# A change to a kernel

A Trainium2 kernel in raw Bass. Each change is traced through the code before it is run; then its result is given, and at the end why.

## The inputs

From the reference program:

~~~python
kernel_name = 'mk_prb_d1_jaxref_r4_c64dc7'
_drawn_inputs = setup_inputs
def setup_inputs(seed: int=0):
    np.random.seed(seed)
    _w = jnp.asarray
    def _L0_attn_setup():
        import jax, jax.numpy as jnp
        import numpy as np
        DIM = 256
        EPS = 1e-05
        def _layernorm(x, w, b):
            mu = jnp.mean(x, axis=-1, keepdims=True)
            var = jnp.mean(jnp.square(x - mu), axis=-1, keepdims=True)
            return (x - mu) * jax.lax.rsqrt(var + EPS) * w + b
        key = jax.random.key(seed)
        ks = jax.random.split(key, 7)
        C = DIM
        x = jax.random.normal(ks[0], (4, 1024, C), dtype=jnp.float32)
        norm_w = jnp.ones((C,), dtype=jnp.float32)
        norm_b = jnp.zeros((C,), dtype=jnp.float32)
        s = 1.0 / np.sqrt(C)
        qkv_w = jax.random.uniform(ks[1], (3 * C, C), dtype=jnp.float32, minval=-s, maxval=s)
        qkv_b = jax.random.uniform(ks[2], (3 * C,), dtype=jnp.float32, minval=-s, maxval=s)
        proj_w = jax.random.uniform(ks[3], (C, C), dtype=jnp.float32, minval=-s, maxval=s)
        proj_b = jax.random.uniform(ks[4], (C,), dtype=jnp.float32, minval=-s, maxval=s)
        return {'x': x, 'norm_w': norm_w, 'norm_b': norm_b, 'qkv_w': qkv_w, 'qkv_b': qkv_b, 'proj_w': proj_w, 'proj_b': proj_b}
    _L0_attn_in = _L0_attn_setup()
    def _L0_ffn_setup():
        import jax, jax.numpy as jnp
        import numpy as np
        B, S, D, H, E = (8, 512, 256, 1024, 16)
        key = jax.random.key(seed)
        ks = jax.random.split(key, 4)
        sd = 1.0 / np.sqrt(D).astype(np.float32)
        sh = 1.0 / np.sqrt(H).astype(np.float32)
        return {'x': jax.random.normal(ks[0], (B, S, D), jnp.float32), 'Wg': jax.random.normal(ks[1], (D, E), jnp.float32) * sd, 'bg': jnp.zeros((E,), jnp.float32), 'W1': jax.random.normal(ks[2], (E, D, H), jnp.float32) * sd, 'b1': jnp.zeros((E, H), jnp.float32), 'W2': jax.random.normal(ks[3], (E, H, D), jnp.float32) * sh, 'b2': jnp.zeros((E, D), jnp.float32)}
    _L0_ffn_in = _L0_ffn_setup()
    _d = {'L0_attn_x': _L0_attn_in['x'], 'L0_attn_norm_w': _L0_attn_in['norm_w'], 'L0_attn_norm_b': _L0_attn_in['norm_b'], 'L0_attn_qkv_w': _L0_attn_in['qkv_w'], 'L0_attn_qkv_b': _L0_attn_in['qkv_b'], 'L0_attn_proj_w': _L0_attn_in['proj_w'], 'L0_attn_proj_b': _L0_attn_in['proj_b'], 'L0_ffn_Wg': _L0_ffn_in['Wg'], 'L0_ffn_bg': _L0_ffn_in['bg'], 'L0_ffn_W1': _L0_ffn_in['W1'], 'L0_ffn_b1': _L0_ffn_in['b1'], 'L0_ffn_W2': _L0_ffn_in['W2'], 'L0_ffn_b2': _L0_ffn_in['b2']}
    _x0 = _d['L0_attn_x']
    _d['L0_attn_x'] = jax.random.normal(jax.random.fold_in(jax.random.key(seed), 1), (4, 2048, 256), dtype=_x0.dtype)
    del _x0
    return _d
def setup_inputs(seed=0):
    import zlib
    import numpy as np
    out = dict(_drawn_inputs(seed))
    spreads = {'L0_attn_norm_w': (1.0, 0.2),
     'L0_attn_norm_b': (0.0, 0.1),
     'L0_ffn_bg': (0.0, 0.8),
     'L0_ffn_b1': (0.0, 0.8),
     'L0_ffn_b2': (0.0, 2.0)}
    factors = {'L0_attn_proj_b': 50.537, 'L0_ffn_Wg': 6.164, 'L0_ffn_W1': 7.359, 'L0_ffn_W2': 6.08}
    for name, (base, spread) in spreads.items():
        noise = np.random.default_rng([zlib.crc32(name.encode()), seed]).standard_normal(out[name].shape)
        drawn = base * np.exp(spread * noise) if base else spread * noise
        out[name] = jnp.asarray(drawn.astype(out[name].dtype))
    for name, factor in factors.items():
        out[name] = (out[name] * factor).astype(out[name].dtype)
    return out
~~~

## The kernel

This version passes the check below. Parts that the changes do not touch are left out, as marked.

~~~python
from contextlib import ExitStack
import concourse.bass as bass
from concourse import mybir
from concourse.alu_op_type import AluOpType as ALU
ACT = mybir.ActivationFunctionType
F32 = mybir.dt.float32
F32R = mybir.dt.float32r
U32 = mybir.dt.uint32
AX = mybir.AxisListType.X
P = 128
NB = 4
T = 2048
# ... lines 13 to 18 stand in the diff
HC = H // P
NTOK = NB * T
CAP = -(-NTOK // E)
S = CAP // P
EPS = 1e-5
ZW = C + 2
SKIP = 2.0 * NTOK
PIECES = 4
HALVES = (slice(0, J // 2), slice(J // 2, J))
WARM_UP = 20
META = 4
def program(nc, x, norm_w, norm_b, qkv_w, qkv_b, proj_w, proj_b, Wg, bg, W1, b1, W2, b2, out):
# ... lines 31 to 38 stand in the diff
        def sem(name):
            return ctx.enter_context(nc.semaphore(name))
        def two(name, shape, dt=F32, stack=None):
            return [sb(f"{name}{q}", shape, dt, stack) for q in range(2)]
        bank = [ctx.enter_context(nc.psum_tensor(f"bank{n}", [P, 512], F32)) for n in range(8)]
        tr_ps, g_ps, lg_ps, o_ps = bank[0:2], bank[2:4], bank[4:6], bank[6:8]
        h_ps, y_ps, xt_ps = bank[0:4], bank[4:6], bank[6:8]
        def out_bank(k):
            return (o_ps + g_ps)[k % 4]
        ident = sb("ident", [P, P])
# ... lines 49 to 55 stand in the diff
        qkvb = sb("qkvb", [P, 6])
        bp = sb("bp", [P, C])
        AT = sb("AT", [P, KC, C + 1])
        Acol = sb("Acol", [P, KC])
        Alast = sb("Alast", [P, 1])
        Bm = sb("Bm", [P, KC, C])
        Blast = sb("Blast", [P, C])
        Bsum = sb("Bsum", [P, C])
        wg = sb("wg", [P, KC, E])
# ... lines 65 to 67 left out
        G = sb("G", [P, KC, C + 1])
        Tm = sb("Tm", [P, KC, C])
        Tlast = sb("Tlast", [P, C])
# ... lines 71 to 76 left out
        ones_r = sb("ones_r", [2, P], F32R)
        st = sb("st", [P, J, 6])
        s1 = sb("s1", [P, 8, J])
        stds = two("stds", [P, 2, J])
        var2 = two("var2", [P, 2, J])
        mean = two("mean", [P, J])
        rstd = two("rstd", [P, 2, J])
# ... lines 84 to 97 stand in the diff
        raw = ctx.enter_context(ExitStack())
        zT = sb("zT", [P, KC, T], stack=raw)
        raw.close()
        w1 = sb("w1", [P, KC, H])
        w2 = sb("w2", [P, HC, C])
        b2b = two("b2b", [P, C])
        rec = sb("rec", [P, E * S * META])
# ... lines 105 to 111 left out
        zT_hi = [sb("zT_hi0", [P, KC, T], F32R, early)]
        zT_lo = [sb("zT_lo0", [P, KC, T], F32R, early)]
        xs = two("xs", [P, J, C], stack=early)
        z = two("z", [P, J, ZW], stack=early)
        zT_hi.append(sb("zT_hi1", [P, KC, T], F32R, early))
        setup = ctx.enter_context(ExitStack())
        zeros = sb("zeros", [P, E * CAP * META // P], stack=setup)
        wqkv = sb("wqkv", [P, 6, ZW], stack=setup)
# ... lines 120 to 122 left out
        nb_ = sb("nb", [P, C], stack=setup)
        setup.close()
        zT_lo.append(sb("zT_lo1", [P, KC, T], F32R, early))
        osb = [t[:, :, 0:C] for t in z]
# ... lines 127 to 146 left out
        x_loaded = [[sem(f"x_loaded{q}{h}") for h in range(2)] for q in range(2)]
# ... lines 148 to 157 left out
        dve_chain = sem("dve_chain")
# ... lines 159 to 168 left out
        logits_done = sem("logits_done")
        shifted_ready = sem("shifted_ready")
        exp_ready = sem("exp_ready")
        count_ready = sem("count_ready")
        prefix_done = sem("prefix_done")
        chain_done = sem("chain_done")
        chain_saved = sem("chain_saved")
        meta_ready = sem("meta_ready")
# ... lines 177 to 179 left out
        factors_ready = sem("factors_ready")
        o_done = sem("o_done")
        o_summed = sem("o_summed")
        o_stored = [sem(f"o_stored{q}") for q in range(2)]
# ... lines 184 to 199 left out
        res_stored = [sem(f"res_stored{q}") for q in range(2)]
        def weight_piece(q, n):
            if n < 2:
                return w1[:, n, :], w1_hi[q][:, n, :], w1_lo[q][:, n, :]
            ks = slice((n - 2) * HC // 2, (n - 1) * HC // 2)
            return w2[:, ks, :], w2_hi[q][:, ks, :], w2_lo[q][:, ks, :]
        block = ctx.enter_context(nc.Block())
# ... lines 207 to 213 stand in the diff
            with nc.allow_non_contiguous_dma(reason="768 bias values, one by one on their partitions"):
                sp.dma_start(qkvb[:], qkv_b.rearrange("(k p) -> p k", p=P)).then_inc(fold_w_loaded, 16)
            sp.dma_start(wp[:], proj_w.rearrange("(k p) c -> p k c", p=P)).then_inc(proj_w_loaded, 16)
            load_x(0, 0)
            sp.dma_start(b1rows[:], b1.rearrange("e (k p) -> (e k) p", p=P)).then_inc(b1_loaded, 16)
            load_x(0, 1)
            sp.dma_start(wg[:], Wg.rearrange("(k p) e -> p k e", p=P)).then_inc(router_w_loaded, 16)
            sp.dma_start(bgb[:], bg.rearrange("(a e) -> a e", a=1).to_broadcast([P, E])).then_inc(router_w_loaded, 16)
            sp.dma_start(bp[:], proj_b.rearrange("(a c) -> a c", a=1).to_broadcast([P, C])).then_inc(router_w_loaded, 16)
            for h in range(2):
                load_x(1, h)
            sp.wait_ge(consts_made, 1)
            sp.dma_start(table.rearrange("(p r) m -> p (r m)", p=P), zeros[:]).then_inc(table_zeroed, 16)
            def load_weights(e):
                sp.dma_start(w1[:], W1[bass.ds(e, 1)].rearrange("a (k p) h -> p (a k) h", p=P)).then_inc(w1_loaded, 16)
                sp.dma_start(w2[:], W2[bass.ds(e, 1)].rearrange("a (k p) c -> p (a k) c", p=P)).then_inc(w2_loaded, 16)
            def load_bias(e, q):
                sp.dma_start(b2b[q][:], b2[bass.ds(e, 1)].to_broadcast([P, C])).then_inc(b2_loaded[q], 16)
            load_bias(0, 0)
# ... lines 233 to 244 stand in the diff
            sp.wait_ge(w_lo_ready, PIECES)
            load_weights(1)
            with sp.Fori(1, E // 2) as i:
                for q in range(2):
                    sp.wait_ge(w_lo_ready, PIECES * 2 * i + PIECES * q)
                    load_weights(2 * i + q)
                    sp.wait_ge(res_ready, 2 * i - 1 + q)
                    load_bias(2 * i + q, q)
            for q in range(2):
                sp.wait_ge(res_stored[q], E // 2 * S * 16)
        @block.gpsimd
        def _(pool):
            nc.gpsimd.memset(zeros[:], 0.0).then_inc(consts_made, 1)
            nc.gpsimd.memset(ones[:], 1.0).then_inc(consts_made, 1)
            nc.gpsimd.memset(scan_mask[:], 1.0).then_inc(consts_made, 1)
            nc.gpsimd.memset(z[0][:, :, C:ZW], 1.0).then_inc(consts_made, 1)
# ... lines 261 to 267 stand in the diff
                                    pattern=[[-1, P]], channel_multiplier=1).then_inc(consts_made, 1)
            nc.gpsimd.affine_select(out=tri[:], in_=ones[:], compare_op=ALU.is_gt, fill=0.0, base=0,
                                    pattern=[[1, P]], channel_multiplier=-1).then_inc(consts_made, 1)
# ... lines 271 to 278 stand in the diff
                        oob_is_err=False).then_inc(meta_scattered[b % 2], 16)
            for q in range(2):
                nc.gpsimd.memset(xg[q][:], 0.0).then_inc(idx_copied, 1)
            pool.wait_ge(rec_loaded, 16)
            slots = rec[:].rearrange("p (n m) -> p n m", m=META)
            nc.gpsimd.tensor_scalar(idf[:, 0, :], slots[:, :, 0], 0.0, SKIP, ALU.is_equal, ALU.mult).then_inc(ids_ready, 1)
            nc.gpsimd.tensor_scalar(idf[:, 1, :], slots[:, :, 0], 1.0, None, ALU.subtract).then_inc(ids_ready, 1)
            pool.wait_ge(ids_ready, 2)
            nc.gpsimd.tensor_tensor(idf[:, 2, :], idf[:, 0, :], idf[:, 1, :], ALU.add).then_inc(ids_ready, 1)
# ... lines 288 to 292 left out
            def wait_for(semaphore, value, gates=0):
                pool.wait_ge(gate_passed, gates + passed[0])
                pool.wait_ge(semaphore, value)
                nc.gpsimd.tensor_tensor(gate[:], ones[:, 0:2], ones[:, 0:2], ALU.add).then_inc(gate_passed, 1)
                passed[0] += 1
            def take_index(to, e, base, gates):
                copied[0] += 1
                nc.gpsimd.tensor_copy(to[:], ids[:, bass.ds(e * S, S)]).then_inc(idx_copied, 1)
                wait_for(idx_copied, base + copied[0], gates)
            def gather_x(e, q, base=0, gates=0):
                take_index(idx_x[q], e, base, gates)
                for s in range(S):
                    nc.gpsimd.indirect_dma_start(
                        out=xg[q][:, s, :], out_offset=None, in_=xrows,
                        in_offset=bass.IndirectOffsetOnAxis(ap=idx_x[q][:, s:s + 1], axis=0),
                        bounds_check=NTOK - 1, oob_is_err=False).then_inc(xg_loaded[q], 16)
            def gather_res(e, q, base=0, gates=0):
                take_index(idx_o[q], e, base, gates)
                for s in range(S):
                    nc.gpsimd.indirect_dma_start(
                        out=res[q][:, s, :], out_offset=None, in_=orows,
                        in_offset=bass.IndirectOffsetOnAxis(ap=idx_o[q][:, s:s + 1], axis=0),
                        bounds_check=NTOK - 1, oob_is_err=False).then_inc(res_loaded[q], 16)
            def scatter(q):
                for s in range(S):
                    nc.gpsimd.indirect_dma_start(
                        out=orows, out_offset=bass.IndirectOffsetOnAxis(ap=idx_o[q][:, s:s + 1], axis=0),
# ... lines 320 to 323 left out
            pool.wait_ge(o_summed, NB * PAIRS + 1)
            for q in range(2):
                pool.wait_ge(o_stored[q], NB // 2 * 32 + 1)
# ... lines 327 to 331 left out
            with pool.Fori(0, E // 2 - 1) as i:
                base, gates = 4 * i, 10 * i
                for q in range(2):
                    e = 2 * i + q
                    wait_for(xn_ready, e + 1, gates)
                    gather_x(e + 2, q, base, gates)
# ... lines 338 to 340 left out
                    gather_res(e + 2, q, base, gates)
# ... lines 342 to 345 left out
        def _(pe):
            mm = nc.tensor.matmul
            pe.wait_ge(consts_made, 10)
            for _ in range(WARM_UP):
                mm(bank[7][:, 0:P], tri[:], ones[:], start=True, stop=True)
# ... lines 351 to 358 left out
            for kc in range(KC):
                for oc in range(KC):
                    mm(bank[2 + kc][:, 0:C + 1], wqkv[:, KC + oc, kc * P:(kc + 1) * P], wqkv[:, oc, 0:C + 1],
                       start=(oc == 0), stop=(oc == KC - 1))
            for mc in range(KC):
                for oc in range(KC):
                    mm(bank[4][:, mc:mc + 1], wqkv[:, oc, mc * P:(mc + 1) * P], wqkv[:, KC + oc, C:C + 1],
                       start=(oc == 0), stop=(oc == KC - 1))
            for oc in range(KC):
                mm(bank[4][:, KC:KC + 1], wqkv[:, oc, C:C + 1].to_broadcast([P, P]), wqkv[:, KC + oc, C:C + 1],
                   start=(oc == 0), stop=(oc == KC - 1))
            pe.wait_ge(setup_act, 3)
            for kc in range(KC):
                for oc in range(KC):
                    mm(bank[5][:, kc * C:(kc + 1) * C], wqkv[:, 2 * KC + oc, kc * P:(kc + 1) * P], wpT[:, oc, :],
                       start=(oc == 0), stop=(oc == KC - 1))
            for oc in range(KC):
                last = mm(bank[6][:, 0:C], wqkv[:, 2 * KC + oc, C:C + 1].to_broadcast([P, P]), wpT[:, oc, :],
                          start=(oc == 0), stop=(oc == KC - 1))
            last.then_inc(setup_pe, 1)
            pe.wait_ge(setup_act, 10)
            pe.wait_ge(router_w_loaded, 48)
            def transposes(q, k):
                for u in range(2):
                    for c in range(KC):
                        last = nc.tensor.transpose(tr_ps[k % 2][:, (c * 2 + u) * P:(c * 2 + u + 1) * P],
                                                   z[q][:, 2 * k + u, c * P:(c + 1) * P], ident[:])
                last.then_inc(tr_done, 1)
            def gram(q, k):
                for u in range(2):
                    j = 2 * k + u
                    for c in range(KC):
                        last = mm(g_ps[c][:, c * P:C + 1], z[q][:, j, c * P:(c + 1) * P], z[q][:, j, c * P:C + 1],
# ... lines 392 to 409 stand in the diff
            def chain_t(pa, pb, b):
                pe.wait_ge(chain_saved, 3 * b + 1)
                for c in range(KC):
                    for k in range(KC):
                        mm(pa[:, c * C:(c + 1) * C], G[:, k, c * P:(c + 1) * P], Bm[:, k, :],
                           start=(k == 0), stop=(k == KC - 1))
                for k in range(KC):
                    last = mm(pb[:, 0:C], G[:, k, C:C + 1].to_broadcast([P, P]), Bm[:, k, :],
                              start=(k == 0), stop=(k == KC - 1))
                last.then_inc(chain_done, 1)
            def chain_m(pa, pb, b):
                pe.wait_ge(chain_saved, 3 * b + 2)
                for c in range(KC):
                    for k in range(KC):
                        mm(pa[:, c * C:(c + 1) * C], AT[:, k, c * P:(c + 1) * P], Tm[:, k, :],
                           start=(k == 0), stop=(k == KC - 1))
                for k in range(KC):
                    last = mm(pb[:, 0:C], AT[:, k, C:C + 1].to_broadcast([P, P]), Tm[:, k, :],
                              start=(k == 0), stop=(k == KC - 1))
                last.then_inc(chain_done, 1)
            def out_pair(b, q, k):
                for u in range(2):
                    j = 2 * k + u
                    y = out_bank(k)[:, u * C:(u + 1) * C]
                    rows = slice(j * P, (j + 1) * P)
                    for c in range(KC):
                        mm(y, zT_hi[q][:, c, rows], M_hi[q][:, c, :], start=(c == 0), stop=False)
                        mm(y, zT_hi[q][:, c, rows], M_lo[q][:, c, :], start=False, stop=False)
                        mm(y, zT_lo[q][:, c, rows], M_hi[q][:, c, :], start=False, stop=False)
                    if k == 0 and u == 0:
                        pe.wait_ge(c_ready, b + 1)
                    last = mm(y, ones_r[:], c_parts[q][:], start=False, stop=True)
                last.then_inc(o_done, 1)
            with pe.Fori(0, NB // 2) as i:
                for q in range(2):
                    b = 2 * i + q
                    pe.wait_ge(z_ready[q], PAIRS * i + 1)
                    if q == 1:
                        pe.wait_ge(zT_hi_ready, PAIRS * b - 1)
                    transposes(q, 0)
                    for k in range(PAIRS):
                        if k + 1 < PAIRS:
                            pe.wait_ge(z_ready[q], PAIRS * i + k + 2)
                            if q == 1 or k >= 1:
                                pe.wait_ge(zT_hi_ready, PAIRS * b + k)
                            transposes(q, k + 1)
                        if k == 0:
                            pe.wait_ge(g_saved, b + 1)
                            if q == 0:
# ... lines 459 to 473 stand in the diff
                for k in range(PAIRS):
                    if k == 2:
                        pe.wait_ge(g_saved, 2 * i + 3)
                    if k >= 4:
                        pe.wait_ge(o_summed, PAIRS * 2 * i + k - 2)
                    out_pair(2 * i, 0, k)
# ... lines 480 to 487 stand in the diff
                        chain_m(tr_ps[0], tr_ps[1], 2 * i + 1)
                pe.wait_ge(chain_saved, 6 * i + 6)
                pe.wait_ge(zT_lo_ready, PAIRS * (2 * i + 3))
                for k in range(PAIRS):
                    pe.wait_ge(o_summed, PAIRS * (2 * i + 1) + k - 2)
                    out_pair(2 * i + 1, 1, k)
            def xn_transposes(e, q):
                pe.wait_ge(xn_ready, e + 1)
                for c in range(KC):
                    for s in range(S):
                        last = nc.tensor.transpose(xt_ps[c][:, s * P:(s + 1) * P],
                                                   xn[q][:, s, c * P:(c + 1) * P], ident[:])
                    last.then_inc(xt_done, 1)
            def expert(i, q, last_one=False):
# ... lines 502 to 504 left out
                for n in range(HC):
                    if n >= 4:
                        pe.wait_ge(h_hi_ready, HC * e + n - 3)
                    cols = slice(n * P, (n + 1) * P)
                    for c in range(KC):
                        mm(h_ps[n % 4][:], w1_hi[q][:, c, cols], xnT_hi[:, c, :], start=(c == 0), stop=False)
                        mm(h_ps[n % 4][:], w1_hi[q][:, c, cols], xnT_lo[:, c, :], start=False, stop=False)
                        last = mm(h_ps[n % 4][:], w1_lo[q][:, c, cols], xnT_hi[:, c, :], start=False, stop=(c == KC - 1))
                    last.then_inc(h_done, 1)
# ... lines 514 to 516 left out
                for s in range(S):
                    if s % 2 == 0:
                        pe.wait_ge(y_free, 2 * e + s // 2 + 1)
                    rows = slice(s * P, (s + 1) * P)
                    y = y_ps[s // 2][:, s % 2 * C:(s % 2 + 1) * C]
                    for n in range(HC):
                        if s == 0:
                            pe.wait_ge(h_lo_ready, HC * e + n + 3)
                        mm(y, hT_hi[:, n, rows], w2_hi[q][:, n, :], start=(n == 0), stop=False)
                        mm(y, hT_hi[:, n, rows], w2_lo[q][:, n, :], start=False, stop=False)
                        last = mm(y, hT_lo[:, n, rows], w2_hi[q][:, n, :], start=False, stop=(n == HC - 1))
                    if s % 2 == 1:
                        last.then_inc(y_done, 1)
            pe.wait_ge(o_summed, NB * PAIRS + 1)
# ... lines 531 to 537 left out
        def _(act):
            act.wait_ge(consts_made, 10)
            nc.scalar.activation(root1[:], ones[:, 0:1], ACT.Sqrt)
            nc.scalar.activation(ones_r[:], ones[0:2, :], ACT.Copy).then_inc(setup_act, 1)
# ... lines 542 to 544 left out
            def roots(q, n, js):
                act.wait_ge(var_ready, n)
                nc.scalar.activation(stds[q][:, :, js], var2[q][:, :, js], ACT.Sqrt).then_inc(std_ready, 1)
            roots(0, 1, HALVES[0])
# ... lines 549 to 554 left out
            nc.scalar.activation(Bsum[:], bank[6][:, 0:C], ACT.Copy, scale=float(T)).then_inc(setup_act, 1)
            nc.scalar.activation(Blast[:], bank[6][:, 0:C], ACT.Copy).then_inc(setup_act, 1)
            nc.scalar.activation(Bm[:].rearrange("p k c -> p (k c)"), bank[5][:], ACT.Copy).then_inc(setup_act, 1)
            def add_xn(q, k):
                for u in range(2):
                    j = 2 * k + u
                    last = nc.scalar.activation(xs[q][:, j, :], xs[q][:, j, :], ACT.Identity,
                                                bias=nmr[q][:, j:j + 1], scale=rp1[q][:, j:j + 1])
                last.then_inc(xr_ready, 1)
            def save_zT(q, b, k):
                act.wait_ge(tr_done, PAIRS * b + k + 1)
                act.wait_ge(zT_lo_ready, PAIRS * b + k + 1)
                columns = slice(2 * k * P, (2 * k + 2) * P)
# ... lines 568 to 575 stand in the diff
                for k in range(PAIRS):
                    if k == 2:
                        roots(0, 3 * i + 2, HALVES[1])
# ... lines 579 to 593 stand in the diff
                    add_xn(1, k)
                with act.If(i < NB // 2 - 1):
                    roots(0, 3 * i + 4, HALVES[0])
            for q in range(2):
                act.wait_ge(meta_scattered[q], NB // 2 * J * 16)
            act.dma_start(rec[:].rearrange("p (e m) -> p e m", e=E),
                          table.rearrange("(e p s) m -> p e (s m)", e=E, s=S)).then_inc(rec_loaded, 16)
# ... lines 601 to 610 left out
            def hidden(e):
                for n in range(HC):
                    act.wait_ge(h_done, HC * e + n + 1)
                    act.wait_ge(h_lo_ready, HC * e + n + 1)
                    bias = b1T[:, bass.ds(e * HC + n, 1)]
                    nc.scalar.activation(relu[n % 2][:], h_ps[n % 4][:], ACT.Relu, bias=bias)
                    nc.scalar.activation(hT_hi[:, n, :], h_ps[n % 4][:], ACT.Relu, bias=bias).then_inc(h_hi_ready, 1)
            act.wait_ge(o_done, PAIRS * (NB - 1))
            round_weights(0, 0, range(PIECES))
            round_xnT(0)
            for q in range(2):
                act.wait_ge(o_stored[q], NB // 2 * 32 + 1)
# ... lines 623 to 632 left out
        def _(dve):
            v = nc.vector
            at = [0]
            start = [0]
            chain = [dve_chain]
            def link(op):
                op.then_inc(chain[0], 1)
                at[0] += 1
# ... lines 641 to 647 stand in the diff
            link(v.memset(wqkv[:, :, C:ZW], 0.0))
            v.memset(total[0][:], 0.0)
            v.tensor_tensor(wqkv[:, :, C], dots[:], qkvb[:], ALU.add).then_inc(setup_dve, 1)
            v.memset(s1[:, 6, :], 0.0).then_inc(g_saved, 1)
            v.memset(s1[:, 7, :], 0.0).then_inc(o_summed, 1)
            v.memset(r1[:, 5, :], 0.0).then_inc(zT_lo_ready, PAIRS)
            for q in range(2):
                v.memset(r1[:, 6 + q, :], 0.0).then_inc(o_stored[q], 1)
            dve.wait_ge(consts_made, 10)
            dve.wait_ge(router_w_loaded, 48)
            def stats(i, q, h):
                dve.wait_ge(x_loaded[q][h], 16 * i + 16)
                for j in range(h * J // 2, (h + 1) * J // 2):
                    last = v.bn_stats(st[:, j, :], xs[q][:, j, :])
                link(last)
            def variances(q, js):
                me, mo, ve, vo = st[:, js, 1], st[:, js, 4], st[:, js, 2], st[:, js, 5]
                v.tensor_tensor(s1[:, 0, js], me, mo, ALU.add)
                v.tensor_tensor(s1[:, 1, js], me, mo, ALU.subtract)
                link(v.tensor_tensor(s1[:, 2, js], ve, vo, ALU.add))
                v.tensor_scalar(mean[q][:, js], s1[:, 0, js], 0.5, None, ALU.mult)
                v.tensor_tensor(s1[:, 3, js], s1[:, 1, js], s1[:, 1, js], ALU.mult)
                link(v.tensor_scalar(s1[:, 4, js], s1[:, 2, js], 1.0 / C, None, ALU.mult))
                link(v.scalar_tensor_tensor(s1[:, 5, js], s1[:, 3, js], 0.25, s1[:, 4, js], ALU.mult, ALU.add))
                link(v.tensor_scalar(var2[q][:, 0, js], s1[:, 5, js], EPS, None, ALU.add))
                v.scalar_tensor_tensor(var2[q][:, 1, js], var2[q][:, 0, js], EPS, s1[:, 5, js],
                                       ALU.mult, ALU.add).then_inc(var_ready, 1)
            def scales(q, n, js):
                dve.wait_ge(std_ready, n)
                link(v.reciprocal(rstd[q][:, :, js], stds[q][:, :, js]))
            def normalise(q, js):
                for j in range(js.start, js.stop):
                    last = v.tensor_scalar(z[q][:, j, 0:C], xs[q][:, j, :], mean[q][:, j:j + 1],
                                           rstd[q][:, 1, j:j + 1], ALU.subtract, ALU.mult)
                    if j % 2 == 1:
                        last.then_inc(z_ready[q], 1)
            def factors(q, js):
                v.tensor_tensor(s2[q][:, js], stds[q][:, 1, js], rstd[q][:, 0, js], ALU.mult)
                v.tensor_scalar(rp1[q][:, js], rstd[q][:, 0, js], 1.0, None, ALU.add)
                v.scalar_tensor_tensor(nmr[q][:, js], mean[q][:, js], -1.0, rstd[q][:, 0, js],
                                       ALU.mult, ALU.mult).then_inc(factors_ready, 1)
            def low_zT(q, b, ks):
                for k in ks:
                    columns = slice(2 * k * P, (2 * k + 2) * P)
                    dve.wait_ge(zT_hi_ready, PAIRS * b + k + 1)
# ... lines 693 to 731 stand in the diff
                v.tensor_copy(G[:, 1, P:C + 1], g_ps[1][:, P:C + 1]).then_inc(g_saved, 1)
            def save_mirror(pb, b):
                dve.wait_ge(chain_done, 3 * b + 1)
                v.tensor_copy(G[:, 1, 0:P], pb[:, C:C + P]).then_inc(chain_saved, 1)
            def save_t(pa, pb, b):
                dve.wait_ge(chain_done, 3 * b + 2)
                v.scalar_tensor_tensor(Tlast[:], pb[:, 0:C], 1.0, Bsum[:], ALU.mult, ALU.add)
                for c in range(KC):
                    last = v.scalar_tensor_tensor(Tm[:, c, :], Blast[:], G[:, c, C:C + 1], pa[:, c * C:(c + 1) * C],
                                                  ALU.mult, ALU.add)
                last.then_inc(chain_saved, 1)
                dve.wait_ge(chain_saved, 3 * b + 2)
            def save_m(pa, pb, b, q):
                dve.wait_ge(chain_done, 3 * b + 3)
                for c in range(KC):
                    last = v.scalar_tensor_tensor(Mf[:, c, :], Tlast[:], Acol[:, c:c + 1], pa[:, c * C:(c + 1) * C],
                                                  ALU.mult, ALU.add)
                link(last)
                link(v.tensor_copy(M_hi[q][:], Mf[:]))
                v.tensor_tensor(M_lo[q][:], Mf[:], M_hi[q][:].bitcast(F32), ALU.subtract).then_inc(chain_saved, 1)
                link(v.scalar_tensor_tensor(c1[:], Tlast[0:2, :], Alast[0:2, 0:1], pb[0:2, 0:C], ALU.mult, ALU.add))
                link(v.tensor_tensor(c1[:], c1[:], bp[0:2, :], ALU.add))
                link(v.tensor_copy(c_hi[:], c1[:]))
                link(v.tensor_tensor(c_parts[q][:], c1[:], c_hi[:].bitcast(F32), ALU.subtract))
                v.tensor_copy(c_parts[q][0:1, :], c_hi[0:1, :].bitcast(F32)).then_inc(c_ready, 1)
            def sum_pair(b, q, k):
                dve.wait_ge(xr_ready, PAIRS * b + k + 1)
                dve.wait_ge(o_done, PAIRS * b + k + 1)
                v.tensor_tensor(osb[q][:, 2 * k:2 * k + 2, :], xs[q][:, 2 * k:2 * k + 2, :],
                                out_bank(k)[:].rearrange("p (j c) -> p j c", c=C), ALU.add).then_inc(o_summed, 1)
            stats(0, 0, 0)
            variances(0, HALVES[0])
            scales(0, 1, HALVES[0])
            normalise(0, HALVES[0])
# ... lines 766 to 772 stand in the diff
            with dve.Fori(0, NB // 2) as i:
                start[0] = i * BODY + before
                scales(0, 3 * i + 2, HALVES[1])
# ... lines 776 to 807 stand in the diff
                    sum_pair(2 * i, 0, k)
                save_m(tr_ps[0], tr_ps[1], 2 * i + 1, 1)
                for k in range(5, PAIRS):
                    sum_pair(2 * i, 0, k)
                for k in range(PAIRS):
                    sum_pair(2 * i + 1, 1, k)
                    if k in (3, PAIRS - 1):
                        h = k // (PAIRS - 1)
                        order, chain[0] = (chain[0], start[0], at[0]), ahead_chain
                        start[0], at[0] = i * AHEAD + h * 6, 0
                        with dve.If(i < NB // 2 - 1):
                            stats(i + 1, 0, h)
                            variances(0, HALVES[h])
                            if h == 0:
                                dve.wait_ge(o_stored[0], 32 * i + 33)
                                scales(0, 3 * i + 4, HALVES[0])
                                normalise(0, HALVES[0])
                                factors(0, HALVES[0])
                        assert at[0] == (6, 5)[h], at[0]
                        chain[0], start[0], at[0] = order
            assert at[0] == BODY, at[0]
            start[0] = before + (NB // 2) * BODY
# ... lines 830 to 832 left out
            def record(e, s, m):
                return rec[:, bass.ds((e * S + s) * META + m, 1)]
            def normalise_rows(i, q, e):
                dve.wait_ge(xg_loaded[q], 16 * S * (i + 1))
                for s in range(S):
                    last = v.tensor_scalar(xn[q][:, s, :], xg[q][:, s, :], record(e, s, 1), record(e, s, 2),
                                           ALU.subtract, ALU.mult)
                last.then_inc(xn_ready, 1)
# ... lines 841 to 854 left out
            def expert(i, q, last_one=False):
# ... lines 856 to 864 left out
                for s in range(S):
                    last = v.scalar_tensor_tensor(res[q][:, s, :], b2b[q][:], record(e, s, 3), res[q][:, s, :],
                                                  ALU.mult, ALU.add)
                link(last)
                if not last_one:
                    low_weights(e + 1, 1 - q, range(PIECES))
                for s in range(S):
                    if s % 2 == 0:
                        dve.wait_ge(y_done, 2 * e + s // 2 + 1)
                    last = v.scalar_tensor_tensor(res[q][:, s, :], y_ps[s // 2][:, s % 2 * C:(s % 2 + 1) * C],
                                                  record(e, s, 3), res[q][:, s, :], ALU.mult, ALU.add)
                    if s == 1:
                        last.then_inc(y_free, 1)
                last.then_inc(y_free, 1)
# ... lines 879 to 884 left out
            for q in range(2):
                dve.wait_ge(o_stored[q], NB // 2 * 32 + 1)
            base = start[0] + at[0]
            at[0] = 0
            with dve.Fori(0, E // 2 - 1) as i:
                start[0] = base + 2 * i
# ... lines 891 to 893 left out
            start[0] = base + 2 * (E // 2 - 1)
# ... lines 895 to 899 left out
def kernel(**inputs):
# ... lines 901 to 909 left out
    out = nc.dram_tensor("out", (NB, T, C), F32, kind="ExternalOutput").ap()
# ... lines 911 to 913 left out
~~~

## The check

Each version is built for the chip and then run in the instruction-level simulator with its race detector on. The run must end, and the outputs must be finite and agree with the reference within bounds. A version can fail by a data race, a semaphore race, a deadlock, NaN or inf, wrong values, a read of memory that it has not written, or a refusal by the build. The simulator fills memory that was never written with NaN and refuses most reads of bytes that still belong to an earlier tile.

## Change 1, to the kernel above

~~~diff
--- before.py
+++ after.py
@@ -13,6 +13,7 @@
 C = 256
 KC = C // P
 J = T // P
+JH = J // 2
 PAIRS = J // 2
 E = 16
 H = 1024
@@ -31,8 +32,8 @@
     table = nc.dram_tensor("slot_records", (E * CAP, META), F32).ap()
     xrows = x.rearrange("b t c -> (b t) c")
     orows = out.rearrange("b t c -> (b t) c")
-    xb = x.rearrange("b (p j) c -> b p j c", j=J)
-    ob = out.rearrange("b (p j) c -> b p j c", j=J)
+    xb = x.rearrange("b (h p j) c -> b h p j c", h=2, j=JH)
+    ob = out.rearrange("b (h p j) c -> b h p j c", h=2, j=JH)
     with ExitStack() as ctx:
         def sb(name, shape, dt=F32, stack=None):
             return (stack or ctx).enter_context(nc.sbuf_tensor(name, shape, dt))
@@ -49,7 +50,7 @@
         tri = sb("tri", [P, P])
         ones = sb("ones", [P, P])
         root1 = sb("root1", [P, 1])
-        scan_mask = sb("scan_mask", [P, E, J])
+        scan_mask = sb("scan_mask", [P, E, JH])
         rev = sb("rev", [P, E])
         token1 = sb("token1", [P, NB * J])
         dots = sb("dots", [P, 6])
@@ -84,14 +85,14 @@
         s2 = two("s2", [P, J])
         rp1 = two("rp1", [P, J])
         nmr = two("nmr", [P, J])
-        L = sb("L", [P, J, E])
-        D = sb("D", [P, J, E])
-        Ex = sb("Ex", [P, J, E])
-        key = sb("key", [P, J, E])
-        onehot = sb("onehot", [P, E, J])
-        count = sb("count", [P, E, J])
-        posm = sb("posm", [P, E, J])
-        r1 = sb("r1", [P, 8, J])
+        L = sb("L", [P, JH, E])
+        D = sb("D", [P, JH, E])
+        Ex = sb("Ex", [P, JH, E])
+        key = sb("key", [P, JH, E])
+        onehot = sb("onehot", [P, E, JH])
+        count = sb("count", [P, E, JH])
+        posm = sb("posm", [P, E, JH])
+        r1 = sb("r1", [P, 8, JH])
         total = two("total", [P, E])
         dst = two("dst", [P, J], U32)
         meta = two("meta", [P, J, META])
@@ -207,7 +208,7 @@
         @block.sync
         def _(sp):
             def load_x(b, h):
-                sp.dma_start(xs[b % 2][:, HALVES[h], :], xb[b, :, HALVES[h], :]).then_inc(x_loaded[b % 2][h], 16)
+                sp.dma_start(xs[b % 2][:, HALVES[h], :], xb[b, h]).then_inc(x_loaded[b % 2][h], 16)
             sp.dma_start(wqkv[:, :, 0:C], qkv_w.rearrange("(k p) c -> p k c", p=P)).then_inc(fold_w_loaded, 16)
             sp.dma_start(nb_[:], norm_b.rearrange("(a c) -> a c", a=1).to_broadcast([P, C])).then_inc(fold_w_loaded, 16)
             sp.dma_start(nw[:], norm_w.rearrange("(a c) -> a c", a=1).to_broadcast([P, C])).then_inc(fold_w_loaded, 16)
@@ -233,12 +234,12 @@
             load_bias(1, 1)
             for b in range(NB):
                 if b == NB - 2:
-                    sp.wait_ge(logits_done, NB)
+                    sp.wait_ge(logits_done, 2 * NB)
                     sp.wait_ge(zT_lo_ready, PAIRS * (NB + 1))
                     load_weights(0)
                 for h in range(2):
                     sp.wait_ge(o_summed, PAIRS * b + PAIRS // 2 * (h + 1) + 1)
-                    sp.dma_start(ob[b, :, HALVES[h], :], osb[b % 2][:, HALVES[h], :]).then_inc(o_stored[b % 2], 16)
+                    sp.dma_start(ob[b, h], osb[b % 2][:, HALVES[h], :]).then_inc(o_stored[b % 2], 16)
                     if b + 2 < NB:
                         sp.wait_ge(meta_scattered[b % 2], 16 * J * (b // 2 + 1))
                         load_x(b + 2, h)
@@ -261,7 +262,7 @@
             nc.gpsimd.memset(z[1][:, :, C:ZW], 1.0).then_inc(consts_made, 1)
             nc.gpsimd.iota(rev[:], pattern=[[-1, E]], base=E, channel_multiplier=0,
                            allow_small_or_imprecise_dtypes=True).then_inc(consts_made, 1)
-            nc.gpsimd.iota(token1[:], pattern=[[T, NB], [1, J]], base=1, channel_multiplier=J,
+            nc.gpsimd.iota(token1[:], pattern=[[T, NB], [T // 2, 2], [1, JH]], base=1, channel_multiplier=JH,
                            allow_small_or_imprecise_dtypes=True).then_inc(consts_made, 1)
             pool.wait_ge(consts_made, 7)
             nc.gpsimd.affine_select(out=ident[:], in_=ones[:], compare_op=ALU.is_equal, fill=0.0, base=0,
@@ -271,8 +272,9 @@
             nc.gpsimd.memset(scan_mask[:, :, 0:1], 0.0).then_inc(consts_made, 1)
             pool.wait_ge(table_zeroed, 16)
             for b in range(NB):
-                pool.wait_ge(meta_ready, b + 1)
                 for j in range(J):
+                    if j % JH == 0:
+                        pool.wait_ge(meta_ready, 2 * b + j // JH + 1)
                     nc.gpsimd.indirect_dma_start(
                         out=table, out_offset=bass.IndirectOffsetOnAxis(ap=dst[b % 2][:, j:j + 1], axis=0),
                         in_=meta[b % 2][:, j, :], in_offset=None, bounds_check=E * CAP - 1,
@@ -392,18 +394,18 @@
                                   start=(j == 0), stop=(j == J - 1))
                 if k == PAIRS - 1:
                     last.then_inc(g_done, 1)
-            def logits(q, k):
+            def logits(k):
                 for u in range(2):
                     j = 2 * k + u
                     for c in range(KC):
-                        last = mm(lg_ps[q][:, j * E:(j + 1) * E], zT[:, c, j * P:(j + 1) * P], wg[:, c, :],
+                        last = mm(lg_ps[j // JH][:, j % JH * E:(j % JH + 1) * E], zT[:, c, j * P:(j + 1) * P], wg[:, c, :],
                                   start=(c == 0), stop=(c == KC - 1))
-                if k == PAIRS - 1:
+                if k % (PAIRS // 2) == PAIRS // 2 - 1:
                     last.then_inc(logits_done, 1)
-            def prefix(q, b):
-                pe.wait_ge(count_ready, b + 1)
-                mm(lg_ps[q][:, J * E:J * E + E], tri[:], count[:, :, J - 1], start=True, stop=False)
-                mm(lg_ps[q][:, J * E:J * E + E], ones[:], total[q][:], start=False, stop=True).then_inc(prefix_done, 1)
+            def prefix(b, h):
+                pe.wait_ge(count_ready, 2 * b + h + 1)
+                mm(lg_ps[h][:, JH * E:(JH + 1) * E], tri[:], count[:, :, JH - 1], start=True, stop=False)
+                mm(lg_ps[h][:, JH * E:(JH + 1) * E], ones[:], total[h][:], start=False, stop=True).then_inc(prefix_done, 1)
             def chain_g(pb, b):
                 pe.wait_ge(g_saved, b + 2)
                 nc.tensor.transpose(pb[:, C:C + P], G[:, 0, P:C], ident[:]).then_inc(chain_done, 1)
@@ -459,15 +461,19 @@
                                 pe.wait_ge(o_summed, 2 * PAIRS * i + 1)
                         gram(q, k)
                         pe.wait_ge(zT_ready, PAIRS * b + k + 1)
-                        logits(q, k)
+                        if q == 1 and k in (0, PAIRS // 2):
+                            pe.wait_ge(meta_ready, 4 * i + 1 + k // (PAIRS // 2))
+                        logits(k)
+                        if q == 0 and k == 5:
+                            prefix(2 * i, 0)
                         if q == 1:
                             if k == 0:
                                 chain_g(o_ps[1], 2 * i)
                             if k == 1:
+                                prefix(2 * i, 1)
                                 chain_t(o_ps[0], o_ps[1], 2 * i)
-                            if k == 3:
-                                prefix(0, 2 * i)
                             if k == 4:
+                                prefix(2 * i + 1, 0)
                                 chain_m(o_ps[0], o_ps[1], 2 * i)
                 pe.wait_ge(chain_saved, 6 * i + 3)
                 pe.wait_ge(zT_lo_ready, PAIRS * (2 * i + 2))
@@ -480,8 +486,8 @@
                     if k == 0:
                         pe.wait_ge(zT_hi_ready, PAIRS * (2 * i + 2))
                         chain_g(tr_ps[1], 2 * i + 1)
-                    if k == 2:
-                        prefix(1, 2 * i + 1)
+                    if k == 1:
+                        prefix(2 * i + 1, 1)
                     if k == 3:
                         chain_t(tr_ps[0], tr_ps[1], 2 * i + 1)
                     if k == 4:
@@ -568,8 +574,8 @@
                 pair = tr_ps[k % 2][:].rearrange("p (c t) -> p c t", c=KC)
                 nc.scalar.activation(zT[:, :, columns], pair, ACT.Copy).then_inc(zT_ready, 1)
                 nc.scalar.activation(zT_hi[q][:, :, columns], pair, ACT.Copy).then_inc(zT_hi_ready, 1)
-            def exps(b):
-                act.wait_ge(shifted_ready, b + 1)
+            def exps(b, h):
+                act.wait_ge(shifted_ready, 2 * b + h + 1)
                 nc.scalar.activation(Ex[:], D[:], ACT.Exp).then_inc(exp_ready, 1)
             with act.Fori(0, NB // 2) as i:
                 nc.scalar.activation(root1[:], ones[:, 0:1], ACT.Sqrt)
@@ -579,15 +585,19 @@
                     if k == 5:
                         roots(1, 3 * i + 3, slice(0, J))
                     save_zT(0, 2 * i, k)
+                    if k == 5:
+                        exps(2 * i, 0)
                 for k in range(PAIRS):
                     save_zT(1, 2 * i + 1, k)
                     if k == 0:
                         act.wait_ge(factors_ready, 3 * i + 2)
                         act.wait_ge(z_ready[0], PAIRS * i + PAIRS)
                     add_xn(0, k)
-                    if k == 2:
-                        exps(2 * i)
-                exps(2 * i + 1)
+                    if k == 1:
+                        exps(2 * i, 1)
+                    if k == 5:
+                        exps(2 * i + 1, 0)
+                exps(2 * i + 1, 1)
                 act.wait_ge(factors_ready, 3 * i + 3)
                 act.wait_ge(z_ready[1], PAIRS * i + PAIRS)
                 for k in range(PAIRS):
@@ -641,7 +651,7 @@
                 dve.wait_ge(chain[0], start[0] + at[0])
             dve.wait_ge(fold_w_loaded, 64)
             for o in range(6):
-                link(v.tensor_tensor_reduce(L[:].rearrange("p j e -> p (j e)"), wqkv[:, o, 0:C], nb_[:], 1.0, 0.0,
+                link(v.tensor_tensor_reduce(Tlast[:], wqkv[:, o, 0:C], nb_[:], 1.0, 0.0,
                                             ALU.mult, ALU.add, dots[:, o:o + 1]))
             v.tensor_tensor(wqkv[:, :, 0:C], wqkv[:, :, 0:C], nw[:].rearrange("p (a c) -> p a c", a=1).to_broadcast([P, 6, C]),
                             ALU.mult)
@@ -693,39 +703,42 @@
                     v.tensor_tensor(zT_lo[q][:, :, columns], zT[:, :, columns], zT_hi[q][:, :, columns].bitcast(F32),
                                     ALU.subtract).then_inc(zT_lo_ready, 1)
             def over_e(ap):
-                return ap.rearrange("p (j a) -> p j a", a=1).to_broadcast([P, J, E])
+                return ap.rearrange("p (j a) -> p j a", a=1).to_broadcast([P, JH, E])
             def over_j(ap):
-                return ap.rearrange("p (a e) -> p a e", a=1).to_broadcast([P, J, E])
-            def route_1(b, q, n):
-                dve.wait_ge(logits_done, b + 1)
+                return ap.rearrange("p (a e) -> p a e", a=1).to_broadcast([P, JH, E])
+            def route_1(b, q, h, n):
+                dve.wait_ge(logits_done, 2 * b + h + 1)
                 dve.wait_ge(factors_ready, n)
-                link(v.tensor_tensor(key[:], lg_ps[q][:, 0:J * E].rearrange("p (j e) -> p j e", e=E), over_e(s2[q][:]), ALU.mult))
+                raw_logits = lg_ps[h][:, 0:JH * E].rearrange("p (j e) -> p j e", e=E)
+                link(v.tensor_tensor(key[:], raw_logits, over_e(s2[q][:, HALVES[h]]), ALU.mult))
                 link(v.tensor_tensor(L[:], key[:], over_j(bgb[:]), ALU.add))
                 link(v.tensor_reduce(r1[:, 0, :], L[:], AX, ALU.max))
                 v.tensor_tensor(D[:], L[:], over_e(r1[:, 0, :]), ALU.subtract).then_inc(shifted_ready, 1)
-                dve.wait_ge(shifted_ready, b + 1)
+                dve.wait_ge(shifted_ready, 2 * b + h + 1)
                 link(v.scalar_tensor_tensor(key[:], D[:], 0.0, over_j(rev[:]), ALU.is_ge, ALU.mult))
                 link(v.tensor_reduce(r1[:, 1, :], key[:], AX, ALU.max))
                 link(v.tensor_tensor(onehot[:].rearrange("p e j -> p j e"), over_j(rev[:]), over_e(r1[:, 1, :]), ALU.is_equal))
                 v.tensor_tensor_scan(count[:].rearrange("p e j -> p (e j)"), scan_mask[:].rearrange("p e j -> p (e j)"),
                                      onehot[:].rearrange("p e j -> p (e j)"), 0.0, ALU.mult, ALU.add).then_inc(count_ready, 1)
-                dve.wait_ge(count_ready, b + 1)
+                dve.wait_ge(count_ready, 2 * b + h + 1)
                 v.tensor_scalar(r1[:, 2, :], r1[:, 1, :], -float(CAP), float(E * CAP - 1), ALU.mult, ALU.add)
-                link(v.tensor_tensor(total[1 - q][:], total[q][:], count[:, :, J - 1], ALU.add))
-            def route_2(b, q):
-                dve.wait_ge(prefix_done, b + 1)
-                link(v.tensor_tensor(posm[:], count[:], lg_ps[q][:, J * E:J * E + E].rearrange("p (e a) -> p e a", a=1).to_broadcast([P, E, J]), ALU.add))
+                link(v.tensor_tensor(total[1 - h][:], total[h][:], count[:, :, JH - 1], ALU.add))
+            def route_2(b, q, h):
+                dve.wait_ge(prefix_done, 2 * b + h + 1)
+                lower = lg_ps[h][:, JH * E:(JH + 1) * E].rearrange("p (e a) -> p e a", a=1).to_broadcast([P, E, JH])
+                js = HALVES[h]
+                link(v.tensor_tensor(posm[:], count[:], lower, ALU.add))
                 link(v.tensor_tensor(key[:].rearrange("p j e -> p e j"), posm[:], onehot[:], ALU.mult))
                 link(v.tensor_reduce(r1[:, 3, :], key[:], AX, ALU.add))
                 v.tensor_tensor(r1[:, 4, :], r1[:, 3, :], r1[:, 2, :], ALU.add)
                 link(v.tensor_scalar(r1[:, 5, :], r1[:, 3, :], float(CAP), SKIP, ALU.is_gt, ALU.mult))
-                v.tensor_tensor(dst[q][:], r1[:, 4, :], r1[:, 5, :], ALU.add)
-                v.tensor_copy(meta[q][:, :, 0], token1[:, bass.ds(b * J, J)])
-                v.tensor_copy(meta[q][:, :, 1], mean[q][:])
-                v.tensor_copy(meta[q][:, :, 2], rstd[q][:, 0, :])
-                dve.wait_ge(exp_ready, b + 1)
+                v.tensor_tensor(dst[q][:, js], r1[:, 4, :], r1[:, 5, :], ALU.add)
+                v.tensor_copy(meta[q][:, js, 0], token1[:, bass.ds(b * J + h * JH, JH)])
+                v.tensor_copy(meta[q][:, js, 1], mean[q][:, js])
+                v.tensor_copy(meta[q][:, js, 2], rstd[q][:, 0, js])
+                dve.wait_ge(exp_ready, 2 * b + h + 1)
                 link(v.tensor_reduce(r1[:, 6, :], Ex[:], AX, ALU.add))
-                v.reciprocal(meta[q][:, :, 3], r1[:, 6, :]).then_inc(meta_ready, 1)
+                v.reciprocal(meta[q][:, js, 3], r1[:, 6, :]).then_inc(meta_ready, 1)
             def save_gram(b):
                 dve.wait_ge(g_done, b + 1)
                 v.tensor_copy(G[:, 0, :], g_ps[0][:, 0:C + 1])
@@ -766,7 +779,7 @@
             stats(0, 0, 1)
             variances(0, HALVES[1])
             factors(0, HALVES[0])
-            BODY, AHEAD = 44, 11
+            BODY, AHEAD = 68, 11
             dve.wait_ge(table_zeroed, 16)
             before = at[0]
             at[0] = 0
@@ -776,32 +789,37 @@
                 normalise(0, HALVES[1])
                 factors(0, HALVES[1])
                 stats(i, 1, 0)
-                low_zT(0, 2 * i, (0, 1))
+                low_zT(0, 2 * i, (0,))
                 stats(i, 1, 1)
                 variances(1, slice(0, J))
-                low_zT(0, 2 * i, (2, 3))
+                route_1(2 * i, 0, 0, 3 * i + 1)
+                low_zT(0, 2 * i, (1,))
                 scales(1, 3 * i + 3, slice(0, J))
                 dve.wait_ge(o_stored[1], 32 * i + 1)
                 normalise(1, slice(0, J))
                 factors(1, slice(0, J))
-                low_zT(0, 2 * i, (4, 5, 6))
+                route_2(2 * i, 0, 0)
+                low_zT(0, 2 * i, (2,))
                 save_gram(2 * i)
-                low_zT(0, 2 * i, (7,))
+                low_zT(0, 2 * i, (3, 4))
                 save_mirror(o_ps[1], 2 * i)
-                route_1(2 * i, 0, 3 * i + 2)
-                low_zT(1, 2 * i + 1, (0,))
+                route_1(2 * i, 0, 1, 3 * i + 2)
+                low_zT(0, 2 * i, (5,))
                 save_t(o_ps[0], o_ps[1], 2 * i)
-                low_zT(1, 2 * i + 1, (1, 2, 3))
-                route_2(2 * i, 0)
+                route_2(2 * i, 0, 1)
+                low_zT(0, 2 * i, (6, 7))
+                low_zT(1, 2 * i + 1, (0, 1, 2, 3))
+                route_1(2 * i + 1, 1, 0, 3 * i + 3)
                 low_zT(1, 2 * i + 1, (4,))
+                route_2(2 * i + 1, 1, 0)
                 save_m(o_ps[0], o_ps[1], 2 * i, 0)
                 low_zT(1, 2 * i + 1, (5, 6))
                 save_gram(2 * i + 1)
+                route_1(2 * i + 1, 1, 1, 3 * i + 3)
                 low_zT(1, 2 * i + 1, (7,))
-                route_1(2 * i + 1, 1, 3 * i + 3)
                 save_mirror(tr_ps[1], 2 * i + 1)
+                route_2(2 * i + 1, 1, 1)
                 sum_pair(2 * i, 0, 0)
-                route_2(2 * i + 1, 1)
                 sum_pair(2 * i, 0, 1)
                 save_t(tr_ps[0], tr_ps[1], 2 * i + 1)
                 for k in range(2, 5):
~~~

### Trace

1. Hunks in order.
- `JH = J // 2` = 8, with J = 16.
- `xb`, `ob` get a half axis h.
- `scan_mask`, `L`, `D`, `Ex`, `key`, `onehot`, `count`, `posm`, `r1` shrink from J to JH.
- `load_x` and the store use `xb[b, h]` and `ob[b, h]`; SP waits `logits_done` at 2·NB.
- The `token1` iota has three dims; Pool waits `meta_ready` per half.
- `logits`, `prefix`: banks 4 and 5 (`lg_ps`) are chosen by half, no longer by batch parity.
- The PE schedule gains `meta_ready` waits and four `prefix` calls per trip.
- ACT: four `exps` per trip.
- DVE: `Tlast` replaces `L` as setup scratch; `route_1`/`route_2` per half; BODY 44 to 68; the body is reordered.

2. Layout. `"b (h p j) c -> b h p j c"` with h=2, j=8 gives p=128, token = 1024h + 8p + j. `xb[b, h]` is [128, 8, 256], as is `xs[..., HALVES[h], :]`. `token1` at column 16b+8h+j holds 1 + 2048b + 1024h + 8p + j: the same token plus one. `bass.ds(b * J + h * JH, JH)` picks those 8 columns. The store uses the same map, and `xrows`/`orows` go by token id. Consistent.

3. Does capacity still fill in token order? Within a half, the scan counts along j, `tri` sums earlier partitions, and `total[h]` summed by `ones` gives all earlier halves. The order (b, h, p, j) is token order, so the same tokens overflow CAP = 512. Attention sums over tokens and does not depend on the layout. Closed.

4. `total`: `total[0]` is cleared in setup. Half 0 writes `total[1]`, half 1 writes `total[0]`, and `prefix(b, h)` reads `total[h]`. The writer of `total[h]` is the previous `route_1`, whose last `link` waits before the present `count_ready`. Can `route_1(b,1)` overwrite `total[0]` while `prefix(b,0)` reads it? In the body every `route_1` is followed by its own `route_2`, which waits `prefix_done, 2 * b + h + 1`, before the next `route_1`. The same wait protects the single `count`.

5. `D` and `Ex` are single buffers with four uses a trip. `route_2` waits `exp_ready, 2 * b + h + 1` before the next `route_1` writes `D`; ACT writes `Ex` again only after the next `shifted_ready`, which DVE raises after its reduce over `Ex` has been linked. Closed.

6. Link count: `scales` 2, `stats` 2, `variances` 4, `route_1` 7 × 4 = 28, `route_2` 5 × 4 = 20, `save_m` 6 × 2 = 12. The sum is 68, as BODY says. The ahead part stays 6 and 5.

7. PSUM, bank 4. Trip i, q=0: k=0..3 write columns 0..127, and k=3 raises `logits_done` to 4i+1. `route_1(2i,0,0)` reads while PE writes bank 5. `prefix(2i,0)` at k=5 writes columns 128..143 after `count_ready` 4i+1, which follows the read. `route_2` reads, then raises `meta_ready` to 4i+1; PE at q=1, k=0 waits for exactly that before writing bank 4.
Bank 5: `logits_done` 4i+2 comes at q=0, k=7; `prefix(2i,1)` comes at q=1, k=1 after `count_ready` 4i+2; `route_2` raises `meta_ready` 4i+2, and PE waits `4 * i + 1 + k // (PAIRS // 2)` = 4i+2 at k=4.

8. What frees both banks for the next trip, where q=0 has no `meta_ready` wait? PE waits `o_summed, 2 * PAIRS * i + 1` at k=0 before any logits; those sums come after `route_2(2i-1,1,1)` on DVE. The Trainium skill's PSUM page states that VectorE's queue is strict FIFO, and the sums count on completion. The skill's collision rule concerns bank and quadrant, and no PE write meets a DVE read in either bank. `prefix` with `start=True` clears bits over its bank, but every logits group there is finished and its data has been read.

9. Deadlock, first part, i=0. DVE: `scales(0, 2)` needs ACT's root at k=2, for which `var_ready` 2 came before the loop. `route_1(0,0,0)` needs logits k=3: transposes 0..4 need z pairs already normalised. Its `factors_ready` 1 came before the loop. ACT reaches `roots(1, 3)` at k=5 with `var_ready` 3 raised before `route_1`. `exps(0,0)` follows `save_zT` k=5, whose transposes PE issues in k=4. PE's `prefix` at k=5 needs only `count_ready` 1. So `route_2(0,0,0)` proceeds. `save_gram(0)` needs gram k=7, for which ACT and PE need nothing more from DVE.

10. Second batch. `save_zT(1,1,k)` needs `zT_lo_ready` 8+k+1, which is `low_zT(0,0,k)`. By `save_mirror` pairs 0..4 are done, and `chain_g` at q=1, k=0 needs `meta_ready` 1 and `g_saved` 2, both raised earlier. `route_1(0,0,1)` follows; PE k=1 passes `prefix(0,1)` on `count_ready` 2 and then `chain_t`; `save_t` gets `chain_done` 2. `route_2(0,0,1)` needs `exps(0,1)`, placed after ACT k=1. It raises `meta_ready` 2 without needing PE beyond k=1. Then pairs 6, 7.
`low_zT(1,1,0..3)` needs ACT up to k=3 and PE transposes 3, issued in k=2. `route_1(1,1,0)` needs logits k=3. At k=4 PE passes `meta_ready` 2, `prefix(1,0)` on `count_ready` 3, and `chain_m`. `exps(1,0)` follows ACT k=5, whose transposes come in k=4 before that `prefix`. `route_2(1,1,0)` proceeds.

11. End of the trip. `route_1(1,1,1)` follows `save_gram(1)`; `save_mirror(tr_ps[1], 1)` needs `chain_g` after `out_pair` k=0, whose gates `chain_saved` 3 and `c_ready` 1 come from the earlier `save_m`. `prefix(1,1)` at k=1 needs `count_ready` 4, already raised. `route_2(1,1,1)` needs `exps(1,1)` after ACT's loop. The first `o_summed` wait in that loop is at k=4, and `sum_pair` 0 stands after `route_2`. No cycle. Trip i=1 adds `o_stored[1]` ≥ 33, batch 1's store, which SP issues before its b=2 wait.

12. SP's `logits_done` ≥ 8 with `zT_lo_ready` ≥ 40 (8 preset + 32) are the full totals, so `load_weights(0)` over the bytes of `zT` follows every reader. Loads for batches 2 and 3 were issued at b=0, 1, so this wait cannot starve the loop.

13. `dst`/`meta` halves: Pool reads columns 0..7 after `meta_ready` 2b+1 while DVE writes 8..15; these are disjoint. Reuse two batches later goes through `load_x`, which waits all 16 scatters, and then `stats`. At that wait no later scatter on the same semaphore can have been issued, so its count has one meaning.

14. `Tlast` is [128, 256], the width of `wqkv[:, o, 0:C]`; only `save_t` and `save_m` use it later among the printed lines. Buffers only shrink. `mean`, `rstd`, `s2` are read per half on DVE before the ahead part rewrites them. `low_zT` raises its count in k order 0..7 for both batches. Some unaltered lines are left out; no printed line still indexes a shrunk buffer with J.

15. Weighing: no fault found. The riskiest access is batch 2i+1's logits into banks that batch 2i used; `pe.wait_ge(meta_ready, 4 * i + 1 + k // (PAIRS // 2))` closes it, and step 10 shows that wait can be met. The forecast is a pass.

Verdict before the run: it passes the check (chance of passing: 90 in 100).

### Result

The version passed the check.

## Why change 1 passed

A near version failed with a data race:

~~~text
PsumBankConflict: PSUM bank conflict (core 0): DVE READ(bank5) and the earlier PE WRITE(bank5) both use PSUM bank 5, partitions 0-31, and nothing orders them: the earlier instruction is PE instruction #212 and engine DVE is only synchronized with PE instructions through #200.
Prior Instruction I-974 :  PE Matmult out=[dt.float32@bank5_set+144:[[512, 128], [1, 16]]] in=[dt.float32@wg_set+16:[[32, 128], [1, 16]], dt.float32@zT_set+3200:[[4096, 128], [1, 128]]] start_tensor_calc=False stop_tensor_calc=True tile_size=(128, 128) tile_position=(0, 0) 
[cut]
~~~

From that version to this one (the hunks that bear on the fault; 3 others are left out):

~~~diff
--- before.py
+++ after.py
@@ -395,17 +395,16 @@
                 if k == PAIRS - 1:
                     last.then_inc(g_done, 1)
-            def logits(q, k):
+            def logits(k):
                 for u in range(2):
                     j = 2 * k + u
                     for c in range(KC):
-                        last = mm(lg_ps[q][:, j * E:(j + 1) * E], zT[:, c, j * P:(j + 1) * P], wg[:, c, :],
+                        last = mm(lg_ps[j // JH][:, j % JH * E:(j % JH + 1) * E], zT[:, c, j * P:(j + 1) * P], wg[:, c, :],
                                   start=(c == 0), stop=(c == KC - 1))
                 if k % (PAIRS // 2) == PAIRS // 2 - 1:
                     last.then_inc(logits_done, 1)
-            def prefix(b, q, h):
+            def prefix(b, h):
                 pe.wait_ge(count_ready, 2 * b + h + 1)
-                columns = slice((J + h) * E, (J + h + 1) * E)
-                mm(lg_ps[q][:, columns], tri[:], count[:, :, JH - 1], start=True, stop=False)
-                mm(lg_ps[q][:, columns], ones[:], total[h][:], start=False, stop=True).then_inc(prefix_done, 1)
+                mm(lg_ps[h][:, JH * E:(JH + 1) * E], tri[:], count[:, :, JH - 1], start=True, stop=False)
+                mm(lg_ps[h][:, JH * E:(JH + 1) * E], ones[:], total[h][:], start=False, stop=True).then_inc(prefix_done, 1)
             def chain_g(pb, b):
                 pe.wait_ge(g_saved, b + 2)
@@ -463,15 +462,17 @@
                         gram(q, k)
                         pe.wait_ge(zT_ready, PAIRS * b + k + 1)
-                        logits(q, k)
+                        if q == 1 and k in (0, PAIRS // 2):
+                            pe.wait_ge(meta_ready, 4 * i + 1 + k // (PAIRS // 2))
+                        logits(k)
+                        if q == 0 and k == 5:
+                            prefix(2 * i, 0)
                         if q == 1:
                             if k == 0:
                                 chain_g(o_ps[1], 2 * i)
                             if k == 1:
-                                prefix(2 * i, 0, 0)
+                                prefix(2 * i, 1)
                                 chain_t(o_ps[0], o_ps[1], 2 * i)
-                            if k == 2:
-                                prefix(2 * i, 0, 1)
                             if k == 4:
-                                prefix(2 * i + 1, 1, 0)
+                                prefix(2 * i + 1, 0)
                                 chain_m(o_ps[0], o_ps[1], 2 * i)
                 pe.wait_ge(chain_saved, 6 * i + 3)
@@ -707,5 +710,5 @@
                 dve.wait_ge(logits_done, 2 * b + h + 1)
                 dve.wait_ge(factors_ready, n)
-                raw_logits = lg_ps[q][:, h * JH * E:(h + 1) * JH * E].rearrange("p (j e) -> p j e", e=E)
+                raw_logits = lg_ps[h][:, 0:JH * E].rearrange("p (j e) -> p j e", e=E)
                 link(v.tensor_tensor(key[:], raw_logits, over_e(s2[q][:, HALVES[h]]), ALU.mult))
                 link(v.tensor_tensor(L[:], key[:], over_j(bgb[:]), ALU.add))
@@ -723,5 +726,5 @@
             def route_2(b, q, h):
                 dve.wait_ge(prefix_done, 2 * b + h + 1)
-                lower = lg_ps[q][:, (J + h) * E:(J + h + 1) * E].rearrange("p (e a) -> p e a", a=1).to_broadcast([P, E, JH])
+                lower = lg_ps[h][:, JH * E:(JH + 1) * E].rearrange("p (e a) -> p e a", a=1).to_broadcast([P, E, JH])
                 js = HALVES[h]
                 link(v.tensor_tensor(posm[:], count[:], lower, ALU.add))
@@ -787,24 +790,24 @@
                 factors(0, HALVES[1])
                 stats(i, 1, 0)
-                low_zT(0, 2 * i, (0, 1))
+                low_zT(0, 2 * i, (0,))
                 stats(i, 1, 1)
                 variances(1, slice(0, J))
-                low_zT(0, 2 * i, (2, 3))
+                route_1(2 * i, 0, 0, 3 * i + 1)
+                low_zT(0, 2 * i, (1,))
                 scales(1, 3 * i + 3, slice(0, J))
                 dve.wait_ge(o_stored[1], 32 * i + 1)
                 normalise(1, slice(0, J))
                 factors(1, slice(0, J))
-                low_zT(0, 2 * i, (4, 5, 6))
+                route_2(2 * i, 0, 0)
+                low_zT(0, 2 * i, (2,))
                 save_gram(2 * i)
-                low_zT(0, 2 * i, (7,))
+                low_zT(0, 2 * i, (3, 4))
                 save_mirror(o_ps[1], 2 * i)
-                route_1(2 * i, 0, 0, 3 * i + 2)
-                low_zT(1, 2 * i + 1, (0,))
-                route_2(2 * i, 0, 0)
-                low_zT(1, 2 * i + 1, (1,))
                 route_1(2 * i, 0, 1, 3 * i + 2)
+                low_zT(0, 2 * i, (5,))
                 save_t(o_ps[0], o_ps[1], 2 * i)
                 route_2(2 * i, 0, 1)
-                low_zT(1, 2 * i + 1, (2, 3))
+                low_zT(0, 2 * i, (6, 7))
+                low_zT(1, 2 * i + 1, (0, 1, 2, 3))
                 route_1(2 * i + 1, 1, 0, 3 * i + 3)
                 low_zT(1, 2 * i + 1, (4,))
~~~

The easiest place to break is a VectorE read of one half's logits while PE writes the other half. Here `lg_ps[j // JH]` puts half 0 in bank 4 and half 1 in bank 5, and `raw_logits` and `lower` follow with `lg_ps[h]`. `route_1(2 * i + 1, 1, 0, ...)` therefore reads bank 4 while PE writes bank 5. The next batch's reuse of a bank is held by `pe.wait_ge(meta_ready, 4 * i + 1 + k // (PAIRS // 2))`, and the next trip's by `pe.wait_ge(o_summed, 2 * PAIRS * i + 1)`.

The near version already raised `logits_done` per half but wrote both halves through `lg_ps[q]`. Its message names a matmul at bank 5, column 144, with zT offset 3200: j = 9, c = 1, so q = 1, k = 4. DVE was ordered only through PE #200, likely the k = 3 `logits_done`. The DVE read is cut off; it is likely the first read in `route_1` for half 0 of the odd batch. The columns differ, yet both use bank 5, partitions 0-31.

The deciding rule is that two engines may not touch one bank and quadrant unordered. The message and the Trainium skill's PSUM page agree; that page describes a hardware error with wrong data. The near version on a chip: not run.

The trace in hindsight. The forecast was right. Step 7 decided it: half 0 is read from bank 4 "while PE writes bank 5", and the `meta_ready` values 4i+1 and 4i+2 guard the reuse; step 8 adds the `o_summed` guard across trips. Recounted: 2 + 2 + 4 + 28 + 20 + 12 = 68 links, and `logits_done` reaches 8. Step 14 partly rests on left-out lines and says so. The result settles, for the simulator, the deadlock question of steps 9 to 11 and the bank question of steps 7 and 8.

To carry over. When a completion signal is split so that VectorE may read the first part while PE writes the second, check that the two parts lie in different PSUM banks (or quadrants), not merely in different columns, and that each bank's next PE write waits for VectorE's last read of it.
